# A change to a kernel

A Trainium2 kernel in Tile. Each change is traced through the code before it is run; then its result is given, and at the end why.

## The inputs

From the reference program:

~~~python
kernel_name = 'mk_adj_preln_d4_adj_512_fc15c1'
~~~

The reference program's inputs, by name, type and shape:

~~~text
x: float32 [64, 256, 512]
adj: float32 [64, 256, 256]
L0_gnn_W: float32 [512, 512]
L0_gnn_a: float32 [1024, 1]
L1_gnn_kernel: float32 [512, 512]
L1_gnn_bias: float32 [512]
L2_gnn_kernel: float32 [512, 512]
L3_gnn_W: float32 [512, 1024]
~~~

## The kernel

This version passes the check below.

~~~python
import math
from contextlib import ExitStack
import concourse.bass as bass
import concourse.tile as tile
from concourse import mybir
from concourse._compat import with_exitstack
from concourse.masks import make_identity
F32 = mybir.dt.float32
AF = mybir.ActivationFunctionType
ALU = mybir.AluOpType
AX = mybir.AxisListType
P = 128
EPS_LN = 1e-5
EPS_DEG = 1e-6
ALPHA = 0.2
NEG_INF = -9000000000000000.0
HOP = 0.25
APART = 12.0
STRETCH = 1.1
SPARE = 0.3
A11, A12, A22, S1, S2, S4, S3 = range(7)
B11, B21, B22, T1, T2, T3, T4N = range(7)
class Op:
    def __init__(self, eng, us, fn, tiles, due, urgent):
        self.eng, self.us, self.fn, self.tiles = eng, us, fn, tiles
        self.due, self.urgent = due, urgent
        self.deps, self.heirs = set(), set()
class Plan:
    def __init__(self):
        self.ops, self.writer, self.readers = [], {}, {}
    def add(self, eng, us, fn, reads, writes, tiles, due, urgent):
        if eng not in ("PE", "DMA"):
            us *= STRETCH
        op = Op(eng, us, fn, tiles, due, urgent)
        for k in reads:
            op.deps |= self.writer.get(k, set())
        for k in writes:
            op.deps |= self.writer.get(k, set()) | self.readers.get(k, set())
        for k in reads:
            self.readers.setdefault(k, set()).add(op)
        for k in writes:
            self.writer[k] = {op}
            self.readers[k] = set()
        self.ops.append(op)
        return op
    def place(self, buffers):
        for i, op in enumerate(self.ops):
            op.at, op.waits, op.ready = i, len(op.deps), 0.0
            for d in op.deps:
                d.heirs.add(op)
            for t in op.tiles:
                t.uses += 1
        for op in reversed(self.ops):
            for h in op.heirs:
                op.due = min(op.due, h.due - (HOP if h.eng != op.eng else 0.0))
            op.due -= op.us
        free = {op.eng: 0.0 for op in self.ops}
        waiting = {e: [op for op in self.ops if op.eng == e and not op.waits] for e in free}
        slots = {tag: [0.0] * n for tag, n in buffers.items()}
        def buffers_for(op):
            at, got = 0.0, {}
            for t in op.tiles:
                for t in [t] + t.partners:
                    if t.slot is None and t not in got:
                        held = [k for u, k in got.items() if u.tag == t.tag]
                        best = min(
                            (s, k) for k, s in enumerate(slots[t.tag] + [math.inf])
                            if k not in held
                        )
                        if best[0] == math.inf:
                            return None
                        at, got[t] = max(at, best[0] + HOP), best[1]
            return (at if got else 0.0), got
        for _ in self.ops:
            choice = None
            for eng, ops in waiting.items():
                here = None
                for op in ops:
                    got = buffers_for(op)
                    if got is None:
                        continue
                    ready = max(op.ready, got[0])
                    spare = SPARE if eng == "PE" else 0.0
                    rank = (max(free[eng], ready + spare), not op.urgent, op.due, op.at)
                    if here is None or rank < here[0]:
                        here = (rank, max(free[eng], ready), op, got[1])
                if here and (choice is None or (here[1], here[0]) < (choice[1], choice[0])):
                    choice = here
            assert choice, "no instruction can start"
            _, start, op, got = choice
            waiting[op.eng].remove(op)
            op.start, end = start, start + op.us
            free[op.eng] = start + op.us / 3 if op.eng == "DMA" else end
            for t, k in got.items():
                t.slot = k
                slots[t.tag][k] = math.inf
            for t in op.tiles:
                t.uses -= 1
                t.last = max(t.last, end)
                if not t.uses:
                    slots[t.tag][t.slot] = t.last
            for h in op.heirs:
                h.waits -= 1
                h.ready = max(h.ready, end + (HOP if h.eng != op.eng else 0.0))
                if not h.waits:
                    waiting[h.eng].append(h)
    def emit(self):
        for op in sorted(self.ops, key=lambda op: (op.start, op.at)):
            op.fn()
class Buffered:
    def __init__(self, shape, tag, name):
        self.shape, self.tag, self.name = shape, tag, name
        self.uses, self.slot, self.last, self.tile, self.partners = 0, None, 0.0, None, []
@with_exitstack
def kernel_body(
    ctx: ExitStack,
    tc: tile.TileContext,
    x: bass.AP,
    adj: bass.AP,
    w0: bass.AP,
    a0: bass.AP,
    w1: bass.AP,
    b1: bass.AP,
    w2: bass.AP,
    w3: bass.AP,
    out: bass.AP,
):
    nc = tc.nc
    B, N, F = x.shape
    O = w0.shape[1]
    NC = N // P
    FC = F // P
    FH = FC // 2
    OH = O // 2
    PSUM = bass.MemoryType.PSUM
    assert NC == 2
    const = ctx.enter_context(tc.tile_pool(name="const", bufs=1))
    sb = ctx.enter_context(tc.tile_pool(name="sb", bufs=1))
    ps = ctx.enter_context(tc.tile_pool(name="ps", bufs=1, space=PSUM))
    plan = Plan()
    class Tiles:
        def __init__(self, name, due):
            self.name, self.due, self.tiles = name, due, {}
        def declare(self, name, shape, pool=None, tag=None):
            tag = pool or tag or name
            self.tiles[name] = Buffered(shape, tag, f"{name}_{self.name}")
        def together(self, first, second):
            self.tiles[first].partners.append(self.tiles[second])
        def __getitem__(self, name):
            t = self.tiles[name]
            if t.tile is None:
                t.tile = (ps if t.tag == "ps" else sb).tile(
                    t.shape, F32, tag=f"{t.tag}{t.slot}", bufs=1, name=t.name
                )
            return t.tile
        def op(self, eng, us, fn, reads=(), writes=(), urgent=False):
            if eng == "DMA":
                us = 2.0 + us / 150.0
            named = [k.split(".")[0] for k in list(reads) + list(writes)]
            tiles = [self.tiles[n] for n in dict.fromkeys(named) if n in self.tiles]
            mine = lambda ks: [k if k[0] == "=" else (self.name, k) for k in ks]
            plan.add(eng, us, lambda: fn(self), mine(reads), mine(writes), tiles, self.due, urgent)
    ident = const.tile([P, P], F32, name="ident")
    eye = const.tile([P, NC, N], F32, name="eye")
    minus_half = const.tile([P, NC], F32, name="minus_half")
    bias = const.tile([P, O], F32, name="bias")
    wa = const.tile([P, 2, F], F32, name="wa")
    wb = [const.tile([P, 7, FH, OH], F32, name=f"wb{n}") for n in range(5)]
    def spread(to, col):
        nc.tensor.transpose(to, col.to_broadcast([P, P]), ident)
    def constants():
        op = Tiles("c", 0.0).op
        op("POOL", 0.6, lambda g: make_identity(nc, ident), (), ["=ident"])
        op("POOL", 0.1, lambda g: nc.gpsimd.memset(minus_half, -0.5), (), ["=half"])
        def put_eye(g):
            nc.gpsimd.memset(eye, 0.0)
            for c in range(NC):
                nc.gpsimd.tensor_copy(eye[:, c, c * P : (c + 1) * P], ident)
        op("POOL", 1.1, put_eye, ["=ident"], ["=eye"])
        op("DMA", 256, lambda g: nc.sync.dma_start(
            bias, b1.rearrange("(u o) -> u o", u=1).to_broadcast([P, O])), (), ["=bias"])
    def logit_weights():
        me = Tiles("l", 0.0)
        op, declare = me.op, me.declare
        declare("wa_col", [P, 2, FC])
        for k in range(FC):
            declare(f"w0{k}", [P, O], tag="junk")
            op("DMA", 256, lambda g, k=k: nc.sync.dma_start(
                g[f"w0{k}"], w0[k * P : (k + 1) * P, :]), (), [f"w0{k}"])
        for j in range(2):
            declare(f"a{j}", [P, O], tag="off")
            op("DMA", 256, lambda g, j=j: nc.sync.dma_start(
                g[f"a{j}"],
                a0[j * O : (j + 1) * O, :].rearrange("o u -> u o").to_broadcast([P, O])),
               (), [f"a{j}"])
        for k in range(FC):
            for j in range(2):
                declare(f"junk{j}{k}", [P, O], tag="junk")
                op("DVE", 0.77, lambda g, j=j, k=k: nc.vector.scalar_tensor_tensor(
                    g[f"junk{j}{k}"], g[f"w0{k}"], 1.0, g[f"a{j}"], ALU.mult, ALU.mult,
                    accum_out=g["wa_col"][:, j, k : k + 1]),
                   [f"w0{k}", f"a{j}"], [f"junk{j}{k}", f"wa_col.{j}"])
        for j in range(2):
            declare(f"pw{j}", [P, F], "ps")
            def go(g, j=j):
                for k in range(FC):
                    spread(g[f"pw{j}"][:, k * P : (k + 1) * P], g["wa_col"][:, j, k : k + 1])
            op("PE", 0.6, go, [f"wa_col.{j}", "=ident"], [f"pw{j}"])
            op("ACT", 0.59, lambda g, j=j: nc.scalar.copy(wa[:, j, :], g[f"pw{j}"]),
               [f"pw{j}"], [f"=wa{j}"])
    def weight_sums(op, n, b12):
        w = wb[n]
        key = lambda i: b12 if i is None else f"=wb{n}.{i}"
        part = lambda g, i: g[b12] if i is None else w[:, i]
        for to, i, j in ((T1, None, B11), (T2, B22, T1), (T3, B22, None), (T4N, B21, T2)):
            op("POOL", 1.28, lambda g, to=to, i=i, j=j: nc.gpsimd.tensor_tensor(
                w[:, to], part(g, i), part(g, j), ALU.subtract),
               [key(i), key(j)], [key(to)])
    def weight(n, w):
        me = Tiles(f"w{n}", 0.0)
        me.declare("b12", [P, FH, OH], tag="b12")
        for at, i, j in ((B11, 0, 0), (None, 0, 1), (B22, 1, 1), (B21, 1, 0)):
            block = w[i * FH * P : (i + 1) * FH * P, j * OH : (j + 1) * OH].rearrange(
                "(k p) o -> p k o", p=P
            )
            me.op("DMA", 256, lambda g, at=at, block=block: nc.sync.dma_start(
                g["b12"] if at is None else wb[n][:, at], block),
                  (), ["b12" if at is None else f"=wb{n}.{at}"])
        weight_sums(me.op, n, "b12")
    def last_weight():
        me = Tiles("w3", 0.0)
        op, declare = me.op, me.declare
        for n in range(2):
            declare(f"b12_{n}", [P, FH, OH], tag="b12")
        for c in range(O // P):
            j, o = divmod(c * P, OH)
            declare(f"w3n{c}", [P, 2 * F], tag="h")
            op("DMA", 512, lambda g, c=c: nc.sync.dma_start(
                g[f"w3n{c}"], w3[c * P : (c + 1) * P, :]), (), [f"w3n{c}"])
            for n in range(2):
                for i in range(NC):
                    pw = f"pw{c}{n}{i}"
                    declare(pw, [P, FH, P], "ps")
                    def go(g, c=c, n=n, i=i, pw=pw):
                        for k in range(FH):
                            f0 = n * F + (i * FH + k) * P
                            nc.tensor.transpose(
                                g[pw][:, k], g[f"w3n{c}"][:, f0 : f0 + P], ident
                            )
                    op("PE", 0.23, go, [f"w3n{c}", "=ident"], [pw])
                    at = (B21 if i else B11) if j == 0 else (B22 if i else None)
                    key = f"b12_{n}" if at is None else f"=wb{3 + n}.{at}"
                    op("ACT", 0.38, lambda g, n=n, at=at, o=o, pw=pw: nc.scalar.copy(
                        (g[f"b12_{n}"] if at is None else wb[3 + n][:, at])[:, :, o : o + P],
                        g[pw]), [pw], [key])
        for n in range(2):
            weight_sums(op, 3 + n, f"b12_{n}")
    def quarter(t, i, j):
        return t[:, i, j * OH : (j + 1) * OH]
    def graph(b):
        me = Tiles(str(b), APART * b)
        op, declare, together = me.op, me.declare, me.together
        XS = ["xs.00", "xs.01", "xs.10", "xs.11"]
        declare("xs", [P, NC, F])
        declare("a_nat", [P, NC, N])
        op("DMA", 512, lambda g: nc.sync.dma_start(
            g["xs"], x[b].rearrange("(c p) f -> p c f", p=P)), (), XS)
        op("DMA", 256, lambda g: nc.sync.dma_start(
            g["a_nat"], adj[b].rearrange("(c p) m -> p c m", p=P)), (), ["a_nat"])
        def norm(l, scale=None):
            st, mv, rs, nb, h = (f"{n}{l}" for n in ("stats", "mv", "rstd", "nb", "h"))
            declare(st, [P, NC, 6], tag="stats")
            declare(mv, [P, NC, 2], tag="mv")
            declare(rs, [P, NC], tag="rstd")
            declare(nb, [P, NC], tag="nb")
            declare(h, [P, NC, F], tag="h")
            for c in range(NC):
                op("DVE", 0.69, lambda g, c=c: nc.vector.bn_stats(g[st][:, c, :], g["xs"][:, c, :]),
                   XS[2 * c : 2 * c + 2], [f"{st}.{c}"])
                op("DVE", 0.18, lambda g, c=c: nc.vector.bn_aggr(g[mv][:, c, :], g[st][:, c, :]),
                   [f"{st}.{c}"], [f"{mv}.{c}"])
            op("POOL", 0.31, lambda g: nc.gpsimd.tensor_scalar_add(g[rs], g[mv][:, :, 1], EPS_LN),
               [f"{mv}.0", f"{mv}.1"], [rs])
            op("POOL", 0.72, lambda g: nc.gpsimd.tensor_tensor(g[rs], g[rs], minus_half, ALU.pow),
               [rs, "=half"], [rs])
            if scale is not None:
                op("DVE", 0.2, lambda g: nc.vector.tensor_tensor(g[rs], g[rs], g[scale], ALU.mult),
                   [rs, scale], [rs])
            op("DVE", 0.3, lambda g: nc.vector.scalar_tensor_tensor(
                g[nb], g[mv][:, :, 0], -1.0, g[rs], ALU.mult, ALU.mult),
               [f"{mv}.0", f"{mv}.1", rs], [nb])
            for c in range(NC):
                op("ACT", 0.81, lambda g, c=c: nc.scalar.activation(
                    g[h][:, c, :], g["xs"][:, c, :], AF.Relu, bias=g[nb][:, c : c + 1],
                    scale=g[rs][:, c : c + 1]), XS[2 * c : 2 * c + 2] + [nb, rs], [f"{h}.{c}"])
        def left_sums(lo, hi, xw, tag):
            declare(xw, [P, 7, FH, P], tag=tag)
            put = lambda *n: [f"{xw}.{i}" for i in n]
            op("ACT", 0.59, lambda g: nc.scalar.copy(
                g[xw][:, A12 : A22 + 1].rearrange("p h k n -> p k h n"),
                g[hi].rearrange("p k (h n) -> p k h n", h=NC)), [hi], put(A12, A22), urgent=True)
            op("ACT", 0.38, lambda g: nc.scalar.copy(g[xw][:, A11], g[lo][:, :, :P]),
               [lo], put(A11), urgent=True)
            op("DVE", 0.43, lambda g: nc.vector.tensor_tensor(
                g[xw][:, S1], g[lo][:, :, P:], g[xw][:, A22], ALU.add),
               [lo] + put(A22), put(S1), urgent=True)
            op("DVE", 0.43, lambda g: nc.vector.tensor_tensor(
                g[xw][:, S2], g[xw][:, S1], g[xw][:, A11], ALU.subtract),
               put(S1, A11), put(S2), urgent=True)
            for i, o in ((A22, S3), (A12, S4)):
                op("POOL", 0.85, lambda g, i=i, o=o: nc.gpsimd.tensor_tensor(
                    g[xw][:, o], g[xw][:, i], g[xw][:, S2], ALU.subtract),
                   put(i, S2), put(o), urgent=True)
        def aggregate(h, moving, l):
            for half in range(2):
                pt = f"pt{l}_{half}"
                declare(pt, [P, FH, N], "ps")
                def go(g, half=half, pt=pt):
                    for kk in range(FH):
                        k = half * FH + kk
                        for c in range(NC):
                            nc.tensor.matmul(
                                g[pt][:, kk, :],
                                lhsT=g[h][:, c, k * P : (k + 1) * P],
                                rhs=g[moving][:, c, :],
                                start=(c == 0),
                                stop=(c == NC - 1),
                            )
                op("PE", 1.73, go, [f"{h}.0", f"{h}.1", moving], [pt])
            together(f"pt{l}_0", f"pt{l}_1")
            left_sums(f"pt{l}_0", f"pt{l}_1", f"xw{l}", "xw")
        PLACE = {(0, 0): 0, (0, 1): 1, (1, 1): 2}
        def project(operands, l, keep, keep_us, total, last):
            kept = f"c{l}"
            declare(kept, [P, 3, OH], tag="c")
            for t in "zyv":
                declare(f"p{t}{l}", [P, OH], "ps")
            def product(bank, left, right, start):
                t = f"p{bank}{l}"
                ends = len(operands) * FH - 1
                def go(g):
                    for i, (xw, n_w) in enumerate(operands):
                        for k in range(FH):
                            at = i * FH + k
                            nc.tensor.matmul(
                                g[t],
                                lhsT=g[xw][:, left, k],
                                rhs=wb[n_w][:, right, k],
                                start=start and at == 0,
                                stop=at == ends,
                                skip_group_check=True,
                            )
                op("PE", 0.864 * len(operands), go,
                   [f"{xw}.{left}" for xw, _ in operands] + [f"=wb{n_w}.{right}" for _, n_w in operands]
                   + ([] if start else [t]), [t])
            def snap(bank, i, j):
                eng, fn = keep(i, j)
                at = PLACE[i, j]
                op(eng, keep_us, lambda g: fn(g, g[kept][:, at], g[f"p{bank}{l}"]),
                   [f"p{bank}{l}", "=bias"], [f"{kept}.{i}{j}"], urgent=True)
            def add(bank, i, j):
                at = PLACE[i, j]
                op("DVE", total[0], lambda g: total[1](g, i, g[kept][:, at], g[f"p{bank}{l}"]),
                   [f"p{bank}{l}", f"{kept}.{i}{j}"], [f"{kept}.{i}{j}"], urgent=True)
            product("z", A11, B11, True)
            snap("z", 0, 0)
            product("v", S1, T1, True)
            product("z", S2, T2, False)
            snap("z", 0, 1)
            product("y", A12, B21, True)
            add("y", 0, 0)
            product("z", S3, T3, False)
            snap("z", 1, 1)
            add("v", 1, 1)
            product("z", A22, T4N, False)
            last(f"pz{l}")
            product("v", S4, B22, False)
            add("v", 0, 1)
        def plain_keep(i, j):
            return "ACT", lambda g, to, block: nc.scalar.copy(to, block)
        plain_total = (0.43, lambda g, i, to, block: nc.vector.tensor_tensor(to, block, to, ALU.add))
        def both(t):
            return t[:, 0:2].rearrange("p a o -> p (a o)")
        def pieces(l):
            kept = f"c{l}"
            return (
                (1, "xs.10", lambda g: g[f"pz{l}"], [f"pz{l}"], lambda g: quarter(g["xs"], 1, 0), ["xs.10"], 256),
                (1, "xs.11", lambda g: g[kept][:, 2], [f"{kept}.11"], lambda g: quarter(g["xs"], 1, 1), ["xs.11"], 256),
                (0, "xs.0", lambda g: both(g[kept]), [f"{kept}.00", f"{kept}.01"], lambda g: g["xs"][:, 0, :], ["xs.00", "xs.01"], 512),
            )
        declare("pa", [P, NC, N], "ps")
        def transpose_a(g):
            for m in range(NC):
                for c in range(NC):
                    nc.tensor.transpose(
                        g["pa"][:, m, c * P : (c + 1) * P],
                        g["a_nat"][:, c, m * P : (m + 1) * P], ident
                    )
        op("PE", 0.45, transpose_a, ["a_nat", "=ident"], ["pa"])
        declare("aT", [P, NC, N])
        op("ACT", 0.59, lambda g: nc.scalar.copy(g["aT"], g["pa"]), ["pa"], ["aT"], urgent=True)
        declare("deg", [P, NC])
        declare("dh", [P, NC])
        declare("rdeg", [P, NC])
        norm(0)
        op("DVE", 0.67, lambda g: nc.vector.tensor_reduce(g["deg"], g["a_nat"], AX.X, ALU.add),
           ["a_nat"], ["deg"])
        op("POOL", 0.36, lambda g: nc.gpsimd.tensor_scalar_add(g["dh"], g["deg"], 1.0), ["deg"], ["dh"])
        op("POOL", 0.72, lambda g: nc.gpsimd.tensor_tensor(g["dh"], g["dh"], minus_half, ALU.pow),
           ["dh", "=half"], ["dh"])
        op("DVE", 0.18, lambda g: nc.vector.tensor_scalar_max(g["rdeg"], g["deg"], EPS_DEG),
           ["deg"], ["rdeg"])
        op("DVE", 0.18, lambda g: nc.vector.reciprocal(g["rdeg"], g["rdeg"]), ["rdeg"], ["rdeg"])
        declare("lg", [P, 2, NC])
        for j in range(2):
            for c in range(NC):
                declare(f"junk{j}{c}", [P, F], tag="junk")
                op("DVE", 0.77, lambda g, j=j, c=c: nc.vector.scalar_tensor_tensor(
                    g[f"junk{j}{c}"], g["h0"][:, c, :], 1.0, wa[:, j, :], ALU.mult, ALU.mult,
                    accum_out=g["lg"][:, j, c : c + 1]),
                   [f"h0.{c}", f"=wa{j}"], [f"junk{j}{c}", f"lg.{j}{c}"])
        declare("pl", [P, N], "ps")
        def spread_logits(g):
            for c in range(NC):
                spread(g["pl"][:, c * P : (c + 1) * P], g["lg"][:, 0, c : c + 1])
        op("PE", 0.23, spread_logits, ["lg.00", "lg.01", "=ident"], ["pl"])
        declare("e", [P, NC, N], tag="mva")
        for c in range(NC):
            op("ACT", 0.47, lambda g, c=c: nc.scalar.activation(
                g["e"][:, c, :], g["pl"], AF.Identity, bias=g["lg"][:, 1, c : c + 1]),
               ["pl", f"lg.1{c}"], [f"e.{c}"], urgent=True)
        E = ["e.0", "e.1"]
        declare("off", [P, NC, N])
        op("DVE", 0.48, lambda g: nc.vector.tensor_scalar(
            g["off"], g["aT"], 0.5, NEG_INF, ALU.is_le, ALU.mult), ["aT"], ["off"])
        op("DVE", 0.69, lambda g: nc.vector.scalar_tensor_tensor(
            g["e"], g["e"], ALPHA, g["e"], ALU.mult, ALU.max), E, E)
        op("DVE", 0.69, lambda g: nc.vector.scalar_tensor_tensor(
            g["e"], g["aT"], 0.5, g["e"], ALU.is_gt, ALU.mult), E + ["aT"], E)
        op("DVE", 0.69, lambda g: nc.vector.tensor_tensor(g["e"], g["e"], g["off"], ALU.add),
           E + ["off"], E)
        declare("top", [P, NC])
        op("DVE", 0.68, lambda g: nc.vector.tensor_reduce(g["top"], g["e"], AX.X, ALU.max, negate=True),
           E, ["top"])
        declare("den", [P, NC])
        for c in range(NC):
            op("ACT", 0.69, lambda g, c=c: nc.scalar.activation(
                g["e"][:, c, :], g["e"][:, c, :], AF.Exp, bias=g["top"][:, c : c + 1],
                accum_out=g["den"][:, c : c + 1]), [f"e.{c}", "top"], [f"e.{c}", f"den.{c}"])
        op("DVE", 0.17, lambda g: nc.vector.reciprocal(g["den"], g["den"]),
           ["den.0", "den.1"], ["den.0", "den.1"])
        for c in range(NC):
            op("DVE", 0.37, lambda g, c=c: nc.vector.tensor_scalar_mul(
                g["e"][:, c, :], g["e"][:, c, :], g["den"][:, c : c + 1]),
               [f"e.{c}", f"den.{c}"], [f"e.{c}", "e"])
        aggregate("h0", "e", 0)
        def elu0(i, key, y, y_keys, to, to_keys, n, tag):
            us = 0.42 if n == 256 else 0.61
            ex = f"ex{tag}"
            declare(ex, [P, n], tag=f"ex{n}")
            op("ACT", us, lambda g: nc.scalar.activation(g[ex], y(g), AF.Relu, scale=-1.0),
               y_keys, [ex], urgent="pz0" in y_keys)
            op("ACT", us, lambda g: nc.scalar.activation(g[ex], g[ex], AF.Exp, scale=-1.0), [ex], [ex])
            us = 0.43 if n == 256 else 0.69
            op("DVE", us, lambda g: nc.vector.scalar_tensor_tensor(
                to(g), y(g), 0.0, to(g), ALU.max, ALU.add), y_keys + to_keys, to_keys,
               urgent="pz0" in y_keys)
            op("DVE", us, lambda g: nc.vector.scalar_tensor_tensor(
                to(g), g[ex], -1.0, to(g), ALU.add, ALU.add), [ex] + to_keys, to_keys)
        first, second, third = pieces(0)
        project([("xw0", 0)], 0, plain_keep, 0.38, plain_total, lambda _: elu0(*first, "a"))
        elu0(*second, "b")
        elu0(*third, "c")
        norm(1, "dh")
        declare("ahT", [P, NC, N], tag="mva")
        op("POOL", 1.28, lambda g: nc.gpsimd.tensor_tensor(g["ahT"], g["aT"], eye, ALU.add),
           ["aT", "=eye"], ["ahT"])
        aggregate("h1", "ahT", 1)
        def scaled(g, i, to, block, j):
            nc.vector.scalar_tensor_tensor(
                to, block, g["dh"][:, i : i + 1], bias[:, j * OH : (j + 1) * OH], ALU.mult, ALU.add
            )
        def scaled_keep(i, j):
            return "DVE", lambda g, to, block: scaled(g, i, to, block, j)
        scaled_total = (0.49, lambda g, i, to, block: nc.vector.scalar_tensor_tensor(
            to, block, g["dh"][:, i : i + 1], to, ALU.mult, ALU.add))
        def relu_add(i, key, y, y_keys, to, to_keys, n):
            op("DVE", 0.43 if n == 256 else 0.69, lambda g: nc.vector.scalar_tensor_tensor(
                to(g), y(g), 0.0, to(g), ALU.max, ALU.add), y_keys + to_keys, to_keys,
               urgent="pz3" in y_keys)
        first, second, third = pieces(1)
        def last1(pz):
            declare("v1", [P, OH], tag="ex256")
            op("DVE", 0.49, lambda g: scaled(g, 1, g["v1"], g[pz], 0), [pz, "=bias"], ["v1"], urgent=True)
            relu_add(1, "xs.10", lambda g: g["v1"], ["v1"], first[4], first[5], 256)
        project([("xw1", 1)], 1, scaled_keep, 0.49, scaled_total, last1)
        relu_add(*second)
        relu_add(*third)
        norm(2)
        declare("mask", [P, NC])
        for c in range(NC):
            declare(f"junkm{c}", [P, F], tag="junk")
            op("ACT", 0.91, lambda g, c=c: nc.scalar.activation(
                g[f"junkm{c}"], g["xs"][:, c, :], AF.Abs, bias=g["xs"][:, c, 0:1], scale=-1.0,
                accum_out=g["mask"][:, c : c + 1]),
               XS[2 * c : 2 * c + 2], [f"junkm{c}", f"mask.{c}"])
        op("DVE", 0.17, lambda g: nc.vector.tensor_scalar(g["mask"], g["mask"], 0.0, None, ALU.is_gt),
           ["mask.0", "mask.1"], ["mask.0", "mask.1"])
        aggregate("h2", "aT", 2)
        def masked(i, key, y, y_keys, to, to_keys, n, tag):
            v = f"v2{tag}"
            declare(v, [P, n], tag=f"ex{n}")
            op("ACT", 0.5 if n == 256 else 0.72, lambda g: nc.scalar.activation(
                g[v], y(g), AF.Relu, scale=g["mask"][:, i : i + 1]), y_keys + [f"mask.{i}"], [v],
               urgent="pz2" in y_keys)
            op("DVE", 0.43 if n == 256 else 0.69, lambda g: nc.vector.tensor_tensor(
                to(g), g[v], to(g), ALU.add), [v] + to_keys, to_keys)
        first, second, third = pieces(2)
        project([("xw2", 2)], 2, plain_keep, 0.38, plain_total, lambda _: masked(*first, "a"))
        masked(*second, "b")
        masked(*third, "c")
        norm(3)
        declare("pr", [P, N], "ps")
        def spread_rdeg(g):
            for c in range(NC):
                spread(g["pr"][:, c * P : (c + 1) * P], g["rdeg"][:, c : c + 1])
        op("PE", 0.23, spread_rdeg, ["rdeg", "mv3.0", "=ident"], ["pr"])
        for c in range(NC):
            op("DVE", 0.43, lambda g, c=c: nc.vector.tensor_tensor(
                g["aT"][:, c, :], g["aT"][:, c, :], g["pr"], ALU.mult), ["pr", "aT"],
               ["aT", f"aT3.{c}"], urgent=True)
        for half in range(2):
            ph = f"ph_{half}"
            declare(ph, [P, FH, N], "ps")
            def transpose_h(g, half=half, ph=ph):
                for kk in range(FH):
                    k = half * FH + kk
                    for c in range(NC):
                        nc.tensor.transpose(
                            g[ph][:, kk, c * P : (c + 1) * P],
                            g["h3"][:, c, k * P : (k + 1) * P], ident
                        )
            op("PE", 0.45, transpose_h, ["h3.0", "h3.1", "=ident"], [ph])
        together("ph_0", "ph_1")
        left_sums("ph_0", "ph_1", "hw", "hw")
        aggregate("h3", "aT", 3)
        project([("hw", 3), ("xw3", 4)], 3, plain_keep, 0.38, plain_total,
                lambda _: relu_add(*pieces(3)[0]))
        _, second, third = pieces(3)
        relu_add(*second)
        relu_add(*third)
        op("DMA", 512, lambda g: nc.sync.dma_start(
            out[b].rearrange("(c p) f -> p c f", p=P), g["xs"]), XS, [])
    constants()
    logit_weights()
    weight(0, w0)
    weight(1, w1)
    weight(2, w2)
    last_weight()
    for b in range(B):
        graph(b)
    buffers = dict(
        xs=5, a_nat=2, aT=5, h=5, mva=4, xw=4, hw=1, c=3, off=2, junk=4, b12=1, ex256=3, ex512=2,
        wa_col=1, ps=8,
    )
    for tag in ("stats", "mv", "rstd", "nb", "deg", "dh", "rdeg", "lg", "top", "den", "mask"):
        buffers[tag] = 6
    plan.place(buffers)
    with tc.manual_schedule():
        plan.emit()
_INS = [
    "x", "adj", "L0_gnn_W", "L0_gnn_a", "L1_gnn_kernel", "L1_gnn_bias",
    "L2_gnn_kernel", "L3_gnn_W",
]
_OUTS = [((64, 256, 512), "float32")]
def kernel(**inputs):
    import numpy as _np
    import concourse.bacc as _bacc
    import concourse.tile as _tile
    from concourse import mybir as _mybir
    from concourse.bass_utils import run_bass_kernel_spmd as _run
    nc = _bacc.Bacc("TRN2", target_bir_lowering=False, num_devices=1)
    arrays, args = {}, []
    for name in _INS:
        a = _np.ascontiguousarray(inputs[name])
        arrays[f"in_{name}_dram"] = a
        args.append(nc.dram_tensor(f"in_{name}_dram", a.shape, _mybir.dt.from_np(a.dtype), kind="ExternalInput").ap())
    for i, (shape, dtype) in enumerate(_OUTS):
        dt = _mybir.dt.from_np(_np.dtype(dtype))
        args.append(nc.dram_tensor(f"out_{i}_dram", shape, dt, kind="ExternalOutput").ap())
    with _tile.TileContext(nc) as tc:
        kernel_body(tc, *args)
    r = _run(nc, [arrays], core_ids=[0])
    got = tuple(r.results[0][f"out_{i}_dram"] for i in range(len(_OUTS)))
    return got[0]
~~~

## The check

Each version is built for the chip and then run in the instruction-level simulator with its race detector on. The run must end, and the outputs must be finite and agree with the reference within bounds. A version can fail by a data race, a semaphore race, a deadlock, NaN or inf, wrong values, a read of memory that it has not written, or a refusal by the build. The simulator fills memory that was never written with NaN and refuses most reads of bytes that still belong to an earlier tile. Tile gives a tile its slot at its first write; tiles of one tag take their slots in the order in which the code first writes them, while other ready work may be reordered; a deadlock over slots is found when the kernel is built.

## Change 1, to the kernel above

~~~diff
--- before.py
+++ after.py
@@ -15,8 +15,8 @@
 ALPHA = 0.2
 NEG_INF = -9000000000000000.0
 HOP = 0.25
-APART = 12.0
-STRETCH = 1.1
+APART = 14.0
+STRETCH = 1.15
 SPARE = 0.3
 A11, A12, A22, S1, S2, S4, S3 = range(7)
 B11, B21, B22, T1, T2, T3, T4N = range(7)
~~~

### Trace

1. The diff has one hunk and two constants.
 - `APART = 12.0` becomes 14.0. It is read only in `me = Tiles(str(b), APART * b)`, the due time of each graph's ops.
 - `STRETCH = 1.1` becomes 1.15. It is read only in `us *= STRETCH`, the modelled length of every op not on PE or DMA.
 - No shape, bank count, tag count or operand is edited. `place` may give different slots, and `emit` a different order.

2. Does a new order break a data dependency? `op.start, op.us` feed `h.ready = max(h.ready, end + ...)`, so an heir starts at or after its producer's end. `emit` sorts on `(op.start, op.at)`. Example: an ACT copy of 0.59 now has us 0.6785 (before 0.649), and its DVE heir is ready 0.25 later. Declared dependencies hold for any positive lengths.

3. Can a slot's new tile be emitted before the old tile's last listed use? `slots[t.tag][t.slot] = t.last` is set once `uses` is 0, and a new holder takes `best[0] + HOP`. Every listed access of the old tile therefore starts earlier than the first write of the new one. That closes it for listed accesses; unlisted ones remain for step 5.

4. Does space grow? `min((s, k) ...)` picks a slot with time 0.0 before any reused one, so 64 graphs touch the same tag slots as before: xs 5, h 5, aT 5, xw 4, ps 8. Eight `[P, 512]` float32 tiles are 2 KiB per partition each, the eight PSUM banks the Trainium skill gives. Space stays put.

5. Which reads are unlisted? `scaled` and `scaled_total` read `g["dh"]`, yet `snap` lists only `p{bank}{l}` and `=bias`, and `add` lists `p{bank}{l}` and the kept block. Thus `dh` reaches `uses == 0` at the `rs` multiply of `norm(1, "dh")`, before project 1.
 - Graph 0 takes dh slot 0, graph 1 slot 1, up to graph 5 in slot 5. Graph 6 takes the earliest released, normally slot 0.
 - The question is whether graph 6 writes `dh` while graph 0 is between norm(1) and the end of project 1. If so, the new tile's first write precedes reads of the old one in program order, which can give a stuck slot.
 - The path to `dh` needs only `a_nat` and `deg`, not `xs`, so the five xs slots do not limit it directly. The limit is lookahead: two a_nat slots, each freed by `transpose_a` and `deg`, which are ranked by due.
 - Graph b+6 is now due 84 later than graph b, against 72 before. Non-PE paths lengthen by 0.05/1.1, about 4.5 percent, while spacing grows 16.7 percent. Lookahead by due should shrink, which moves away from the collision. Rank still puts start time first, so this is a tendency, not a proof.

6. Can `place` reach `assert choice`? Three hold-and-wait places stand out.
 - `mva` has 4 slots. `ahT` needs only `aT` and `eye`, so it may take a slot before the same graph's `e`. Four `ahT` held by graphs without `e` would stick.
 - `pa` holds a PSUM bank until `aT` has a slot. Transposes far ahead could fill banks that `pt` pairs need.
 - `off` is shared by a0, a1 and the graphs' masks, with 2 slots.
 In all three the danger is later graphs running too far ahead. With spacing 14, graph 3 sits at 42 rather than 36 and graph 5 at 70 rather than 60, so weights and earlier graphs win more ties. The greedy result cannot be computed exactly by hand, but nothing printed forces a stall.

7. PSUM accumulation: `product("z", S2, T2, False)` uses start=False after `snap("z", 0, 0)`. The `pz` keys order product, snap, product, since the second product writes `pz` and so depends on its readers. A bank is held until the last use of that tile, so no other `start=True` enters it. The skill's rule that a first matmul clears a whole bank's bits is met by z, y and v each having their own bank.

8. Partners: `together` reserves both `pt` banks at the first op, so neither half waits while holding the other. The `hw` single slot is taken by `left_sums` and freed by that graph's project 3. Nothing there depends on the constants beyond timing.

9. Weighing: listed dependencies and slot reuse are safe for any constants. The riskiest access is the unlisted `g["dh"]` read in project 1. What keeps it from collision is six slots plus limited lookahead, and the larger spacing should tighten that. A planning stall or a stuck slot is the likeliest failure, possible but not shown. The forecast is a pass.

Verdict before the run: it passes the check (chance of passing: 79 in 100).

### Result

The version deadlocked.

~~~text
DeadlockException: Deadlock detected!
Tile dh_10_1696 (needed by I-1697, InstTensorScalarPtr from kernel.py::408) is waiting for a slot of tag 'dh4' of pool 'sb' (bufs=1); all of that tag's slots are held by dh_4_760.
If the tiles on a line above must be live at the same time, raise bufs= for their tag or give some of them another tag.
  line 591, in kernel: with _tile.TileContext(nc) as tc:
~~~

## Trying a fix

Step 5 found it: `dh_10_1696` waits for `dh4`, held by `dh_4_760`, because project 1's reads are unlisted. A repair can list `dh` in `snap`, `add` and `last1`; more slots would leave the early release. The `APART` and `STRETCH` line changes together set it off.

~~~diff
--- before.py
+++ after.py
@@ -334,4 +334,5 @@
             kept = f"c{l}"
             declare(kept, [P, 3, OH], tag="c")
+            scales = ["dh"] if l == 1 else []
             for t in "zyv":
                 declare(f"p{t}{l}", [P, OH], "ps")
@@ -358,9 +359,9 @@
                 at = PLACE[i, j]
                 op(eng, keep_us, lambda g: fn(g, g[kept][:, at], g[f"p{bank}{l}"]),
-                   [f"p{bank}{l}", "=bias"], [f"{kept}.{i}{j}"], urgent=True)
+                   [f"p{bank}{l}", "=bias"] + scales, [f"{kept}.{i}{j}"], urgent=True)
             def add(bank, i, j):
                 at = PLACE[i, j]
                 op("DVE", total[0], lambda g: total[1](g, i, g[kept][:, at], g[f"p{bank}{l}"]),
-                   [f"p{bank}{l}", f"{kept}.{i}{j}"], [f"{kept}.{i}{j}"], urgent=True)
+                   [f"p{bank}{l}", f"{kept}.{i}{j}"] + scales, [f"{kept}.{i}{j}"], urgent=True)
             product("z", A11, B11, True)
             snap("z", 0, 0)
@@ -492,5 +493,5 @@
         def last1(pz):
             declare("v1", [P, OH], tag="ex256")
-            op("DVE", 0.49, lambda g: scaled(g, 1, g["v1"], g[pz], 0), [pz, "=bias"], ["v1"], urgent=True)
+            op("DVE", 0.49, lambda g: scaled(g, 1, g["v1"], g[pz], 0), [pz, "=bias", "dh"], ["v1"], urgent=True)
             relu_add(1, "xs.10", lambda g: g["v1"], ["v1"], first[4], first[5], 256)
         project([("xw1", 1)], 1, scaled_keep, 0.49, scaled_total, last1)
~~~

With all `dh` reads listed, `uses` reaches 0 only after project 1, so `place` starts the first write of a later `dh` after them. Space and slot counts stay the same. The new risk is that six longer-held `dh` slots make `place` meet its assertion, or that the shifted order uncovers another fault. Earlier graphs are due first and `dh` waits do not hold `a_nat`, so that risk is small. Chance of passing: 88 in 100.

The patched version passed the check.

The run confirms that listing `dh` to the end of project 1 removes the deadlock; the patched version was not run on a chip. The patch cures the fault for the check, keeps both new constants and gives up only earlier reuse of a `dh` slot. "together set it off" is unproven, since no run separates the two constants. The one-way `partners` list in `together` is another place to mend.

## Why change 1 failed

A slot counted free by `place` is free only of the uses its ops list. Under `manual_schedule` with `bufs=1` per planned slot, Tile makes the new tile's first write wait for all accessors of the old one, listed or not, and a read emitted after that write likely cannot come first. Before the change, only the order that happened to be chosen kept the build from this deadlock.

On a chip. The build stops while the instructions are being ordered, so no program exists and nothing reaches a chip.

The trace in hindsight. Step 5 found the exact place and named the failure that came, a stuck slot, then discounted it: "Lookahead by due should shrink, which moves away from the collision." That was assumed. In `rank`, the start time comes before `op.due`, so spacing only breaks ties, and the 16.7 against 4.5 percent comparison bounds nothing.

Its lookahead limit also fails when counted. `a_nat` is freed by `transpose_a` and `deg`, and neither needs an `aT` slot. Graphs 4 to 8 can hold the five `aT` slots while graph 9's `pa` waits in a bank and graph 10's `a_nat` is loaded, so `dh` of graph 10 can be written. No run shows that exact state, but the count shows that six slots give no guarantee.

Step 9 repeats the error with "six slots plus limited lookahead". Step 6's `mva`, bank and `off` suspicions are not what the message reports, and those arrangements stand in the patched version too. Step 8 holds a false step that did not decide the result: `together` appends only to the partners of the first tile, so if the op of half 1 is chosen first it takes `pt{l}_1` alone, and half 0 can still wait for a bank while that one is held.

To carry over. When a change alters the costs, due times or slot counts of a hand-written planner, compare every tile a closure touches with the keys its op lists; Tile still makes the slot's next tile wait for an unlisted read, but where that slot can be reused, only the order that happens to be chosen keeps the build from a deadlock.
